# A change to a kernel

A Trainium2 kernel in raw Bass. Each change is traced through the code before it is run; then its result is given, and at the end why.

## The inputs

From the reference program:

~~~python
kernel_name = 'mk_gnn_resnorm_d4_gnn_r8_2c6a7d'
~~~

The reference program's inputs, by name, type and shape:

~~~text
x: float32 [12500, 32]
src: int32 [400000]
dst: int32 [400000]
edge_attr_2: float32 [400000, 2]
edge_attr_3: float32 [400000, 3]
edge_attr_5: float32 [400000, 5]
edge_weight: float32 [400000]
edge_weight1: float32 [400000, 1]
L0_gnn_W: float32 [6, 8, 8]
L1_gnn_weight: float32 [4, 4, 32, 32]
L2_gnn_g: float32 [32, 96]
L2_gnn_mu: float32 [3, 2]
L2_gnn_sigma: float32 [3, 2]
L2_gnn_root: float32 [32, 32]
L2_gnn_bias: float32 [32]
L3_gnn_w1: float32 [1, 64]
L3_gnn_b1: float32 [64]
L3_gnn_w2: float32 [64, 384]
L3_gnn_b2: float32 [384]
~~~

## The kernel

This version passes the check below. Parts that the changes do not touch are left out, as marked.

~~~python
import concourse.bass as bass
from concourse import mybir
from contextlib import ExitStack
import math
F32 = mybir.dt.float32
I32 = mybir.dt.int32
U32 = mybir.dt.uint32
ALU = mybir.AluOpType
ACT = mybir.ActivationFunctionType
AX = mybir.AxisListType
N, E = 12500, 400000
P = 128
TP = E // P
NP, NJ = 125, 100
T = 25
BODY = 5
IT = TP // (T * BODY)
NB, BL = 640, 625
LN_EPS = 1e-5
C3 = 0.5773502588272095
C6 = 0.40824830532073975
QA = 0.3162277638912201
QB = 0.18257418274879456
QC = 0.3651483654975891
PAD = 2000
NT1 = 3250
# ... lines 27 to 29 left out
    def __init__(self, h):
        self.h, self.base, self.inside, self.per = h, 0, 0, {}
class Val:
    def __init__(self, sem, base, const, loop, lag=0):
        self.sem, self.base, self.const, self.loop, self.lag = sem, base, const, loop, lag
    def before(self):
        return Val(self.sem, self.base, self.const, self.loop, self.lag + 1)
    def at(self, loop, i):
        if self.loop is None:
            return self.base + self.const
        per = self.loop.per[self.sem]
        if loop is self.loop:
            return i * per + (self.base + self.const - per * self.lag)
        return self.base + per * (self.loop.n - 1) + self.const
class Late:
    def __init__(self, found, key):
        self.found, self.key = found, key
    def vals(self):
        got = self.found[self.key]
        return [v.before() for v in (got if isinstance(got, list) else [got])]
class Loop:
    def __init__(self, n):
        self.n, self.ops, self.per = n, [], {}
class Plan:
    def __init__(self):
        self.ops, self.sems, self.loop = [], [], None
    def sem(self, h):
        s = Sem(h)
        self.sems.append(s)
        return s
    def inc(self, s, n):
        if self.loop:
            s.inside += n
            return Val(s, s.base, s.inside, self.loop)
        s.base += n
        return Val(s, s.base, 0, None)
    def op(self, eng, fn, waits=(), sem=None, n=1):
        v = self.inc(sem, n) if sem else None
        flat, todo = [], list(waits)
        while todo:
            w = todo.pop(0)
            if isinstance(w, (list, tuple)):
                todo = list(w) + todo
            elif w:
                flat.append(w)
        (self.loop.ops if self.loop else self.ops).append((eng, fn, flat, sem, n))
        return v
    def begin(self, n):
        self.loop = Loop(n)
    def end(self):
        L, self.loop = self.loop, None
        for s in self.sems:
            if s.inside:
                L.per[s] = s.inside
                s.base += L.n * s.inside
                s.inside = 0
        self.ops.append(L)
    def now_in(self, s):
        return Val(s, s.base, s.inside, self.loop)
    def now(self, s):
        return Val(s, s.base, 0, None)
    def emit(self, name, e):
        def one(o, loop, i):
            eng, fn, waits, sem, n = o
            if eng != name:
                return
            for w in waits:
                for v in (w.vals() if isinstance(w, Late) else [w]):
                    e.wait_ge(v.sem.h, v.at(loop, i))
                    if name == "sync" and loop is not None:
                        e.sem_inc(self.pool2.h, 1)
            if name == "gpsimd" and loop is not None and waits:
                e.sem_inc(self.pool.h, 1)
            ins = fn(e, i) if fn else None
# ... lines 104 to 115 left out
def gnn_kernel(nc, x, src, dst, ea2, ea3, ea5, ew, ew1, W0, W1, G2, MU, SG, ROOT, BIAS, w1, b1, w2, b2, out,
               begin=0, stages=9):
    ctx = ExitStack()
    with ctx:
        ctx.enter_context(nc.allow_non_contiguous_dma(reason="small strided loads of weights and block heads"))
        def sb(name, shape, dt=F32):
            return ctx.enter_context(nc.sbuf_tensor("s_" + name, shape, dt))
        pl = Plan()
        def sem(name):
            return pl.sem(ctx.enter_context(nc.semaphore("m_" + name)))
        def dram(name, shape, dt=F32):
            return nc.dram_tensor("d_" + name, shape, dt, kind="Internal").ap()
        scan_d = dram("scan", [E, 32])
# ... lines 129 to 132 left out
        pay_d = dram("pay", [P * NT1, 4], U32)
        til_d = dram("til", [NT1])
# ... lines 135 to 140 left out
        ta = sb("ta", [P, NJ * 32])
# ... lines 142 to 144 left out
        io125 = sb("io125", [P, 125])
# ... lines 146 to 151 left out
        mfix = sb("mfix", [P, P])
        ones = sb("ones", [P, P])
        fe = sb("fe", [P, 1], U32)
        tails = sb("tails", [P, 32])
        frow = sb("frow", [P, 32])
        cst = sb("cst", [P, 8])
# ... lines 158 to 162 left out
        ARENA = 34700
        arena = sb("arena", [P, ARENA])
        class Carve:
            def __init__(self):
                self.at = 0
            def __call__(self, n, dt=F32):
                o = self.at
                self.at += n
                assert self.at <= ARENA, self.at
                v = arena[:, o:o + n]
                return v if dt == F32 else v.bitcast(dt)
        psall = ctx.enter_context(nc.psum_tensor("psall", [P, 4096], F32))
        ps = [psall[:, 512 * i:512 * i + 512] for i in range(8)]
        dv, ac, pe, po = sem("dv"), sem("ac"), sem("pe"), sem("po")
        pl.pool = sem("idle")
        pl.pool2 = sem("idle2")
        s_ld = sem("ld")
        s_ld2 = sem("ld2")
        s_cp = sem("cp")
        s_fx = sem("fx")
        s_fi = sem("fi")
        s_st = [sem(f"st{i}") for i in range(2)]
        s_ix = [sem(f"ix{i}") for i in range(3)]
        s_at = [sem(f"at{i}") for i in range(3)]
        s_ng = sem("ng")
        s_dr = [sem(f"dr{i}") for i in range(3)]
        s_row = [sem(f"row{i}") for i in range(2)]
        s_out = sem("out")
        s_g = [[sem(f"g{l}_{i}") for i in range(3)] for l in range(4)]
        s_bg = [sem(f"bg{i}") for i in range(3)]
        s_sc = [sem(f"sc{i}") for i in range(2)]
        for eng, s in (("vector", dv), ("scalar", ac), ("tensor", pe), ("gpsimd", po)):
            pl.op(eng, None, sem=s, n=PAD)
        for s in s_row:
            pl.op("sync", None, sem=s, n=16)
        last = {}
        def V(fn, *waits):
            last["v"] = pl.op("vector", fn, [last.get("v"), *waits], dv)
            return last["v"]
        def A(fn, *waits):
            last["a"] = pl.op("scalar", fn, [last.get("a"), *waits], ac)
            return last["a"]
        def M(fn, *waits):
            return pl.op("tensor", fn, waits, pe)
        def G(fn, *waits):
            last["g"] = pl.op("gpsimd", fn, [last.get("g"), *waits], po)
            return last["g"]
        def D(s, fn, *waits, eng="sync"):
            return pl.op(eng, fn, waits, s, 16)
        def loop_begin(n):
            pl.begin(n)
            last["v0"], last["a0"] = last.pop("v", None), last.pop("a", None)
            for eng, s in (("vector", dv), ("scalar", ac)):
                pass
        def barrier():
            vals = [pl.now(s) for s in pl.sems if s.base]
            for eng in ("sync", "scalar", "vector", "tensor", "gpsimd"):
                pl.op(eng, None, vals)
        def bc(ap, dims):
            return ap.to_broadcast(dims)
        def memset(ap, v, *w):
            return V(lambda e, i: e.memset(ap, v), *w)
        x_v = x.rearrange("(p j) f -> p (j f)", p=NP)
        src_v = src.rearrange("(p t) -> p t", p=P)
        dst_v = dst.rearrange("(p t) -> p t", p=P)
        cv = Carve()
# ... lines 229 to 239 left out
        def small(dst_ap, src_ap):
            D(s_ix[2], lambda e, i: e.dma_start(dst_ap, src_ap), eng="scalar")
# ... lines 242 to 275 left out
        CEN = [-1.0, -0.333333283662796, 0.3333333730697632, 1.0]
# ... lines 277 to 280 left out
        cv = Carve()
# ... lines 282 to 302 left out
        rel = [None] * 6
# ... lines 304 to 314 left out
        v = memset(cst[0:1, 0:1], 0.0)
        D(s_ld, lambda e, i: e.dma_start(cle_d[1:N + 1].rearrange("(p j) -> p j", p=NP), cle[0:NP]), v)
        w = D(s_ld, lambda e, i: e.dma_start(cle_d[0:1].rearrange("(p j) -> p j", p=1), cst[0:1, 0:1]))
        w = D(s_ld2, lambda e, i: e.dma_start(prevc[0:NP], cle_d[0:N].rearrange("(p j) -> p j", p=NP)), w)
        V(lambda e, i: e.tensor_tensor(cnt[0:NP, :], cle[0:NP], prevc[0:NP], ALU.subtract), w)
        V(lambda e, i: e.tensor_scalar(rc[0:NP, :], cnt[0:NP, :], 1.0, None, ALU.max))
        V(lambda e, i: e.reciprocal(rc[0:NP, :], rc[0:NP, :]))
        V(lambda e, i: e.tensor_scalar(bcf[0:NP], cnt[0:NP, :], 0.0, float(2 * E), ALU.is_equal, ALU.mult))
        V(lambda e, i: e.scalar_tensor_tensor(out=bcf[0:NP], in0=cle[0:NP], scalar=-1.0, in1=bcf[0:NP],
                                              op0=ALU.add, op1=ALU.add))
        V(lambda e, i: e.tensor_copy(endi[0:NP, :], bcf[0:NP]))
        V(lambda e, i: e.tensor_tensor(sgg[:, :], sgg[:, :], sgg[:, :], ALU.mult))
        V(lambda e, i: e.tensor_scalar(sgg[:, :], sgg[:, :], 1e-15, None, ALU.add))
        V(lambda e, i: e.reciprocal(sgg[:, :], sgg[:, :]))
        for k in range(4):
            memset(cst[:, k:k + 1], CEN[k])
        barrier()
        def buckets():
            cv = Carve()
            pay = cv(4 * TP, U32)
            payf = pay.bitcast(F32)
            pv = pay.rearrange("p (t c) -> p t c", c=4)
            pf = payf.rearrange("p (t c) -> p t c", c=4)
            hi = cv(TP)
            wa = cv(TP)
            wi = cv(TP, I32)
            pos = cv(TP)
            adr = cv(TP, U32)
            io_i = cv(125, I32)
            hb_ = cv(625)
            tot, tls, cum, bst = cv(125), cv(125), cv(125), cv(125)
            tli = cv(125, I32)
            O = [cv(320).bitcast(BF16).rearrange("p (s b) -> p s b", s=5)[:, :, 0:125] for _ in range(5)]
            tm = cv(640).rearrange("p (s b) -> p s b", s=5)[:, :, 0:125]
            trib, ntrib, oneb = (cv(64).bitcast(BF16) for _ in range(3))
            zr = cv(512)
            l_s = D(s_ld, lambda e, i: e.dma_start(wi, src_v))
            g = G(lambda e, i: e.iota(io_i, [[1, 125]], base=0, channel_multiplier=0))
            V(lambda e, i: e.tensor_copy(io125[:, :], io_i), g)
            V(lambda e, i: e.tensor_copy(wa, wi), l_s)
            V(lambda e, i: e.tensor_scalar(hi, wa, 0.01, -0.495, ALU.mult, ALU.add))
            V(lambda e, i: e.tensor_scalar(hi, hi, 0.0, None, ALU.max))
            V(lambda e, i: e.tensor_copy(wi, hi))
            V(lambda e, i: e.tensor_copy(hi, wi))
            V(lambda e, i: e.scalar_tensor_tensor(out=wa, in0=hi, scalar=-100.0, in1=wa, op0=ALU.mult, op1=ALU.add))
            V(lambda e, i: e.tensor_scalar(pos, wa, 99.5, None, ALU.is_ge))
            V(lambda e, i: e.tensor_tensor(hi, hi, pos, ALU.add))
            V(lambda e, i: e.scalar_tensor_tensor(out=wa, in0=pos, scalar=-100.0, in1=wa, op0=ALU.mult, op1=ALU.add))
            V(lambda e, i: e.tensor_scalar(pos, wa, -0.5, None, ALU.is_le))
            V(lambda e, i: e.tensor_tensor(hi, hi, pos, ALU.subtract))
            v = V(lambda e, i: e.scalar_tensor_tensor(out=pf[:, :, 1], in0=pos, scalar=100.0, in1=wa, op0=ALU.mult, op1=ALU.add))
            l_d = D(s_ld, lambda e, i: e.dma_start(wi, dst_v), v)
            l_u = D(s_fx, lambda e, i: e.dma_start(pf[:, :, 2:4], ea2.rearrange("(p t) d -> p t d", p=P)), v)
            V(lambda e, i: e.tensor_copy(wa, wi), l_d)
            V(lambda e, i: e.tensor_scalar(wa, wa, 9.0, None, ALU.mult), l_u)
            for c, f in ((2, 3.0), (3, 1.0)):
                for k in (1, 2):
                    V(lambda e, i, c=c, k=k: e.tensor_scalar(pos, pf[:, :, c], CEN[k], None, ALU.is_ge))
                    V(lambda e, i, f=f: e.scalar_tensor_tensor(out=wa, in0=pos, scalar=f, in1=wa, op0=ALU.mult, op1=ALU.add))
            V(lambda e, i: e.tensor_copy(pv[:, :, 0], wa))
            V(lambda e, i: e.tensor_copy(trib, tri[:, :]))
            V(lambda e, i: e.tensor_scalar(ntrib, tri[:, :], -1.0, 1.0, ALU.mult, ALU.add))
            V(lambda e, i: e.memset(oneb, 1.0))
            v = memset(zr, 0.0)
            R5s = psall[:, 0:640].rearrange("p (s b) -> p s b", s=5)[:, :, 0:125]
            def both(lhsT, rhs, start, *w):
                M(lambda e, i: e.matmul(R5s[:, 0:4], lhsT, rhs[:, 0:4], start=start, stop=True, skip_group_check=True), *w)
                return M(lambda e, i: e.matmul(R5s[:, 4], lhsT, rhs[:, 4], start=start, stop=True, skip_group_check=True))
            M(lambda e, i: e.matmul(R5s[:, 0:4], ones[0:1, :], zr[0:1].rearrange("p (a b) -> p a b", a=4)[:, :, 0:125], start=True, stop=True, skip_group_check=True), v)
            M(lambda e, i: e.matmul(R5s[:, 4], ones[0:1, :], zr[0:1, 0:125], start=True, stop=True, skip_group_check=True))
            barrier()
            h5 = hi.rearrange("p (s t) -> p s t", s=5)
            p5 = pos.rearrange("p (s t) -> p s t", s=5)
            iob = io125[:, :].unsqueeze(1).to_broadcast([P, 5, 125])
            def onehot(k, *w):
                return pl.op("vector", lambda e, i, k=k: e.tensor_tensor(
                    O[k % 5], h5[:, :, bass.ds(i * 25 + k, 1)].to_broadcast([P, 5, 125]), iob, ALU.is_equal), w, dv)
            pl.begin(25)
            fin, rel, lastm = {}, {}, None
            for k in range(25):
                v = onehot(k, rel.get(k % 5) or Late(fin, k % 5))
                m = both(oneb, O[k % 5], False, v)
                rel[k % 5] = fin[k % 5] = m
            pl.end()
            V(lambda e, i: e.tensor_copy(hb_.rearrange("p (s b) -> p s b", s=5), R5s), m)
            hv = hb_.rearrange("p (s b) -> p s b", s=5)
            V(lambda e, i: e.tensor_reduce(tot, hv.rearrange("p s b -> p b s"), AX.X, ALU.add))
            V(lambda e, i: e.tensor_scalar(tot, tot, 127.0, None, ALU.add))
            V(lambda e, i: e.tensor_copy(tli, tot))
            V(lambda e, i: e.tensor_scalar(tli, tli, 7, None, ALU.arith_shift_right))
            V(lambda e, i: e.tensor_copy(tls, tli))
            memset(zr, 1.0)
            V(lambda e, i: e.tensor_tensor_scan(cum, zr[:, 0:125], tls, 0.0, ALU.mult, ALU.add))
            V(lambda e, i: e.tensor_tensor(bst, cum, tls, ALU.subtract))
            V(lambda e, i: e.tensor_scalar(bst, bst, 128.0, None, ALU.mult))
            for f in range(5):
                V(lambda e, i, f=f: e.tensor_tensor(tot, bst, hv[:, f], ALU.add))
                V(lambda e, i, f=f: e.tensor_copy(hv[:, f], bst))
                v = V(lambda e, i, f=f: e.tensor_copy(bst, tot))
            M(lambda e, i: e.matmul(R5s[:, 0:4], ones[0:1, :], hv[0:1, 0:4], start=True, stop=True, skip_group_check=True), v)
            m0 = M(lambda e, i: e.matmul(R5s[:, 4], ones[0:1, :], hv[0:1, 4], start=True, stop=True, skip_group_check=True))
            barrier()
            pl.begin(25)
            fin, rel = {}, {}
            for k in range(25):
                onehot(k, rel.get(k % 5) or Late(fin, k % 5))
                v = pl.now_in(dv)
                m = both(trib, O[k % 5], False, v)
                v = pl.op("vector", lambda e, i, k=k: e.tensor_tensor(tm, O[k % 5], R5s, ALU.mult),
                          [m, rel.get("tm") or Late(fin, "tm")], dv)
                v2 = pl.op("vector", lambda e, i, k=k: e.tensor_reduce(p5[:, :, bass.ds(i * 25 + k, 1)], tm, AX.X, ALU.add), [v], dv)
                rel["tm"] = fin["tm"] = v2
                m = both(ntrib, O[k % 5], False, v)
                rel[k % 5] = fin[k % 5] = m
            pl.end()
            barrier()
            V(lambda e, i: e.tensor_copy(wi, pos))
            V(lambda e, i: e.tensor_scalar(adr.bitcast(I32), wi, 7, None, ALU.arith_shift_right))
            V(lambda e, i: e.tensor_scalar(wi, wi, 127, None, ALU.bitwise_and))
            V(lambda e, i: e.tensor_copy(wa, adr.bitcast(I32)))
            V(lambda e, i: e.tensor_copy(pos, wi))
            V(lambda e, i: e.scalar_tensor_tensor(out=wa, in0=pos, scalar=float(NT1), in1=wa, op0=ALU.mult, op1=ALU.add))
            v = V(lambda e, i: e.tensor_copy(adr, wa))
            tid_i = io_i[:, 0:26]
            tid, cc = tot[:, 0:26], tls[:, 26:52]
            g = G(lambda e, i: e.iota(tid_i, [[1, 26]], base=0, channel_multiplier=26), v)
            m = M(lambda e, i: e.matmul(ps[2][0:125, 0:1], cum[0:1, :], ones[0:1, 0:1], start=True, stop=True), v)
            m = M(lambda e, i: e.matmul(ps[3][0:125, 0:1], tls[0:1, :], ones[0:1, 0:1], start=True, stop=True), m)
            V(lambda e, i: e.tensor_copy(tid[0:NP], tid_i[0:NP]), g)
            big = hi[0:NP, 0:26 * 25]
            V(lambda e, i: e.memset(cst[0:NP, 5:6], 0.0))
            for b in range(0, 125, 25):
                V(lambda e, i, b=b: e.tensor_tensor(
                    big.rearrange("p (t b) -> p t b", t=26), cum[0:NP, b:b + 25].unsqueeze(1).to_broadcast([NP, 26, 25]),
                    tid[0:NP].unsqueeze(2).to_broadcast([NP, 26, 25]), ALU.is_le))
                V(lambda e, i, b=b: e.tensor_reduce(bst[0:NP, 0:26], big.rearrange("p (t b) -> p t b", t=26), AX.X, ALU.add))
                if b == 0:
                    V(lambda e, i: e.tensor_copy(hb_[0:NP, 0:26], bst[0:NP, 0:26]))
                else:
                    v = V(lambda e, i: e.tensor_tensor(hb_[0:NP, 0:26], hb_[0:NP, 0:26], bst[0:NP, 0:26], ALU.add))
            w = D(s_ld, lambda e, i: e.dma_start(til_d.rearrange("(p j) -> p j", p=NP), hb_[0:NP, 0:26]), v)
            V(lambda e, i: e.tensor_scalar(mean[0:NP, 0:1], ps[3][0:NP, 0:1], 0.0, float(5 * E), ALU.is_equal, ALU.mult), m)
            V(lambda e, i: e.tensor_tensor(mean[0:NP, 0:1], ps[2][0:NP, 0:1], mean[0:NP, 0:1], ALU.add))
            V(lambda e, i: e.tensor_scalar(mean[0:NP, 0:1], mean[0:NP, 0:1], -1.0, None, ALU.add))
            V(lambda e, i: e.tensor_scalar(var[0:NP, :], io125[0:NP, 0:NJ], float(NT1), mean[0:NP, 0:1], ALU.mult, ALU.add))
            V(lambda e, i: e.tensor_copy(endb[0:NP, :], var[0:NP, :]))
            barrier()
            kc = arena[:, 4 * TP:4 * TP + NT1]
            w = D(s_ld, lambda e, i: e.dma_start(kc, til_d.rearrange("(o t) -> o t", o=1).to_broadcast([P, NT1])), w)
            V(lambda e, i: e.tensor_tensor(xr[:, 1:NT1], kc[:, 1:NT1], kc[:, 0:NT1 - 1], ALU.is_equal), w)
            memset(xr[:, 0:1], 0.0)
            iv = ta[:, 0:2600].rearrange("p (t c) -> p t c", c=4)
            memset(ta[:, 0:2600], 0.0)
            v = memset(iv[:, :, 1:2], -1.0)
            for q in range(5):
                w = D(s_fx, lambda e, i, q=q: e.dma_start(
                    pay_d.rearrange("(p t) c -> p (t c)", p=P)[:, 2600 * q:2600 * q + 2600], ta[:, 0:2600].bitcast(U32)), v)
            for t in range(TP):
                pl.op("gpsimd", lambda e, i, t=t: e.indirect_dma_start(
                    pay_d, bass.IndirectOffsetOnAxis(ap=adr[:, t:t + 1], axis=0), pay[:, 4 * t:4 * t + 4], None),
                    [w] if t == 0 else [], s_sc[t % 2], 16)
            barrier()
        def table(layer):
            cv = Carve()
            if layer == 3:
                st = cv(NJ * 48)
                sv = st[0:NP].rearrange("p (j c) -> p j c", c=48)
# ... lines 482 to 487 left out
                D(s_st[0], lambda e, i: e.dma_start(T3_d.rearrange("(p j) c -> p (j c)", p=NP), st[0:NP]), v)
                barrier()
                return
            C = {0: 128, 1: 512, 2: 128}[layer]
# ... lines 492 to 519 left out
            S = {0: 512, 1: 4608, 2: 384}[layer]
# ... lines 521 to 577 left out
        def edges(layer):
            cv = Carve()
            CW = {0: 128, 1: 128, 2: 96, 3: 48}[layer]
            tab = {0: T0_d, 1: T1_d, 2: T2_d, 3: T3_d}[layer]
            NG = 3
            gb = [cv(T * CW) for _ in range(NG)]
            idx = [cv(T, U32) for _ in range(3)]
            AW = {0: 9, 1: 4, 2: 2, 3: 3}[layer]
# ... lines 586 to 602 left out
            def tmp(n):
                o = off[0]
                off[0] += T * n
                assert off[0] <= sm.shape[1], off
                return sm[:, o:o + T * n].rearrange("p (t c) -> p t c", t=T)
            if layer == 3:
                HS = [cv(P * T), agg[:, :], xr[:, 0:P * T]]
# ... lines 610 to 613 left out
                YS = [cv(T * 20) for _ in range(3)]
# ... lines 615 to 621 left out
            elif layer == 1:
                B, e1, MK, PR, LH, W4, UU = tmp(8), tmp(4), tmp(6), tmp(12), tmp(4), tmp(4), tmp(2)
                OH = [cv(T * NJ) for _ in range(2)]
                MS = [cv(T * 32) for _ in range(2)]
            elif layer == 2:
                DF, GS = tmp(6), tmp(3)
            else:
                Rn, SQ, n2, qm = tmp(3), tmp(3), tmp(1), tmp(4)
                o_ = off[0]
                M0 = sm[:, o_:o_ + 640]
                pp = sm[:, o_ + 640:o_ + 1840]
            barrier()
            last.clear()
            def tv(c, o, w_):
                return c[:, o * T:(o + w_) * T].rearrange("p (t c) -> p t c", t=T)
            def b3(a, n):
                return a.unsqueeze(3).to_broadcast([P, a.shape[1], a.shape[2], n])
            def bm2(a, n):
                return a.unsqueeze(2).to_broadcast([P, a.shape[1], n, a.shape[2]])
            rel_now, rel_final = {}, {}
            def free(key):
                return rel_now.get(key) or Late(rel_final, key)
            def release(key, *v):
                rel_now[key] = rel_final[key] = list(v)
            def VV(fn, *w):
                last["v"] = pl.op("vector", fn, [last.get("v") or Late(rel_final, "lastv"), *w], dv)
                rel_final["lastv"] = [last["v"]]
                return last["v"]
            def VX(fn, *w):
                last["v"] = pl.op("vector", fn, list(w), dv)
                rel_final["lastv"] = [last["v"]]
                return last["v"]
            def AA(fn, *w):
                last["a"] = pl.op("scalar", fn, [last.get("a") or Late(rel_final, "lasta"), *w], ac)
                rel_final["lasta"] = [last["a"]]
                return last["a"]
            def GG(fn, *w):
                last["g"] = pl.op("gpsimd", fn, [last.get("g") or Late(rel_final, "lastg"), *w], po)
                rel_final["lastg"] = [last["g"]]
                return last["g"]
# ... lines 662 to 670 left out
            def ysl(sl):
                y = YS[sl].rearrange("p (t c) -> p t c", t=T)
                return y[:, :, 0:3], y[:, :, 3:8], y[:, :, 8:11], y[:, :, 11:20]
            def slot3(kk):
                return (kk % BODY) % 3
            def loads3(kk, first=False):
                sl = slot3(kk)
                off_ = (lambda i: 0) if first else (lambda i: i * (T * BODY) + kk * T)
                w_ = [] if first else [free(("y", sl)), free(("H1", sl))]
                ahead["at"] = D(s_at[sl], lambda e, i: e.dma_start(
                    at[sl], ea3_d[:, bass.ds(off_(i) * 3, T * 3)]), *w_)
                ahead["dr"] = D(s_dr[sl], lambda e, i: e.dma_start(
                    dr[sl][0:1].rearrange("o (p t) -> o p t", p=P),
                    ew_d.rearrange("(o p) t -> o p t", o=1)[:, :, bass.ds(off_(i), T)]), *w_)
            def R3(kk):
                a3 = at[slot3(kk)].rearrange("p (t d) -> p t d", d=3)
                VV(lambda e, i: e.tensor_tensor(SQ, a3, a3, ALU.mult), ahead["at"])
                v = VV(lambda e, i: e.tensor_reduce(n2, SQ, AX.X, ALU.add))
                ahead["n2"] = AA(lambda e, i: e.activation(n2, n2, ACT.Sqrt), v)
            def Y3(kk):
# ... lines 691 to 702 left out
                X_, Y_, Z_ = (Rn[:, :, c:c + 1].to_broadcast([P, T, 2]) for c in range(3))
# ... lines 704 to 716 left out
            def H3(kk, part=range(7)):
                nonlocal hb
                sl = slot3(kk)
                HP = P * T
# ... lines 721 to 733 left out
            RS = [g % 3 for g in range(24)] + [1]
# ... lines 735 to 764 left out
            def chunk(k):
# ... lines 766 to 769 left out
                def tt(i, k=k):
                    return i * (T * BODY) + k * T
# ... lines 772 to 777 left out
                if layer == 0:
                    for o, w_, a_ in ((0, 1, ew1), (1, 3, ea3), (4, 5, ea5)):
                        va = D(s_at[s], lambda e, i, s=s, tt=tt, o=o, w_=w_, a_=a_: e.dma_start(
                            at[s][:, o * T:(o + w_) * T], a_.rearrange("(p t) d -> p (t d)", p=P)[:, bass.ds(tt(i) * w_, T * w_)]),
                            free(("g", s)))
                elif layer == 2:
                    va = D(s_at[s], lambda e, i, s=s, tt=tt: e.dma_start(
                        at[s], ea2.rearrange("(p t) d -> p (t d)", p=P)[:, bass.ds(tt(i) * 2, T * 2)]), free(("g", s)))
                elif layer == 3:
                    loads3(k + 1)
                for t in range(T):
                    vg = pl.op("gpsimd", lambda e, i, s=s, t=t: e.indirect_dma_start(
                        gb[s][:, t * CW:(t + 1) * CW], None, tab,
                        bass.IndirectOffsetOnAxis(ap=at[s].bitcast(U32)[:, 4 * t:4 * t + 1] if layer == 1 else idx[s][:, t:t + 1], axis=0)),
                        [vi, free(("g", s))] if t == 0 else [], s_g[layer][s], 16)
                am = AA(lambda e, i, s2=s2, tt=tt: e.activation(
                    mrv[s2][:, :, 1:T + 1], msk[:, bass.ds(tt(i), T)].unsqueeze(1).to_broadcast([P, 32, T]), ACT.Copy),
                    free(("scan", s2)))
                S = sit[s2]
                if layer == 0:
                    a0, a1, a2 = tv(att, 0, 1), tv(att, 1, 3), tv(att, 4, 5)
                    w7 = work[:, 0:7 * T * 24].rearrange("p (m t c) -> p m t c", m=7, t=T)
                    w4 = work[:, 7 * T * 24:].rearrange("p (t u m) -> p t u m", t=T, u=8)
                    VV(lambda e, i: e.tensor_copy(s1x[:, :, 0:3], a1), va)
                    VV(lambda e, i: e.tensor_copy(s1x[:, :, 3:5], a1[:, :, 0:2]))
                    VV(lambda e, i: e.tensor_scalar(sn, s1x[:, :, 2:5], -1.0, None, ALU.mult))
                    for o0, st_, f in ((2, 4, 0), (1, 2, 1), (5, 2, 3)):
# ... lines 805 to 871 left out
                elif layer == 2:
                    a2 = att.rearrange("p (t d) -> p t d", d=2)
                    DV = DF.rearrange("p t (k d) -> p t k d", k=3)
# ... lines 875 to 888 left out
                else:
# ... lines 890 to 894 left out
                    FX = g0[:, :, 8:48].rearrange("p t (v c) -> p t v c", c=5)
# ... lines 896 to 899 left out
                    GG(lambda e, i: e.tensor_scalar(Gt[0], FX[:, :, :, 0:3], N1 * C3 * Y0, None, ALU.mult), vg, free(("G", sl)))
# ... lines 901 to 959 left out
                ar_ = AA(lambda e, i, s2=s2: e.activation(
                    row[s2][0:np_].rearrange("p (t f) -> p t f", t=T), sov[s2][0:np_, :, 1:T + 1].rearrange("p f t -> p t f"), ACT.Copy),
                    vs, prow)
                release(("so", s2), ar_)
                vr = D(s_row[s2], lambda e, i, s2=s2, tt=tt: e.dma_start(
                    scan_d[0:np_ * tp_, :].rearrange("(p t) f -> p (t f)", p=np_)[:, bass.ds(tt(i) * 32, T * 32)], row[s2][0:np_]), ar_, eng="scalar")
                release(("row", s2), vr)
            for k in range(BODY):
                chunk(k)
            pl.end()
            last.clear()
            barrier()
            w = None
            if layer != 1:
                v = V(lambda e, i: e.tensor_copy(tails[:, :].unsqueeze(2), sov[(BODY - 1) % 2][:, :, T:T + 1]))
                m = M(lambda e, i: e.matmul(ps[0][:, 0:32], mfix[:, :], tails[:, :], start=True, stop=True), v)
                w = pl.op("gpsimd", lambda e, i: e.indirect_dma_start(
                    frow[:, :], None, scan_d, bass.IndirectOffsetOnAxis(ap=fe[:, 0:1], axis=0)), [], s_fi, 16)
                v = V(lambda e, i: e.tensor_tensor(frow[:, :], frow[:, :], ps[0][:, 0:32], ALU.add), m, w)
                w = pl.op("gpsimd", lambda e, i: e.indirect_dma_start(
                    scan_d, bass.IndirectOffsetOnAxis(ap=fe[:, 0:1], axis=0), frow[:, :], None), [v], s_fi, 16)
            v = memset(agg[0:NP, :], 0.0)
            for j in range(NJ):
                w = pl.op("gpsimd", lambda e, i, j=j: e.indirect_dma_start(
                    agg[0:NP, 32 * j:32 * j + 32], None, scan_d,
                    bass.IndirectOffsetOnAxis(ap=(endb if layer == 1 else endi)[0:NP, j:j + 1], axis=0), bounds_check=E - 1, oob_is_err=False),
                    [v, w] if j == 0 else [], s_ng, 16)
            r3 = lambda a: a[0:NP, :].rearrange("p (j c) -> p j c", c=32)
            bj = lambda a: a[0:NP, :].unsqueeze(2).to_broadcast([NP, NJ, 32])
            if layer == 2:
                V(lambda e, i: e.tensor_tensor(r3(agg), r3(agg), bj(rc), ALU.mult), w)
                V(lambda e, i: e.tensor_tensor(xs[0:NP, :], agg[0:NP, :], xr[0:NP, 0:NJ * 32], ALU.add))
            else:
                V(lambda e, i: e.tensor_tensor(xs[0:NP, :], xs[0:NP, :], agg[0:NP, :], ALU.add), w)
            V(lambda e, i: e.tensor_reduce(mean[0:NP, :], r3(xs), AX.X, ALU.add))
            V(lambda e, i: e.tensor_scalar(mean[0:NP, :], mean[0:NP, :], 1.0 / 32, None, ALU.mult))
            V(lambda e, i: e.tensor_tensor(r3(xs), r3(xs), bj(mean), ALU.subtract))
            V(lambda e, i: e.tensor_tensor(ta[0:NP, :], xs[0:NP, :], xs[0:NP, :], ALU.mult))
            V(lambda e, i: e.tensor_reduce(var[0:NP, :], r3(ta), AX.X, ALU.add))
            v = V(lambda e, i: e.tensor_scalar(var[0:NP, :], var[0:NP, :], 1.0 / 32, LN_EPS, ALU.mult, ALU.add))
            a = A(lambda e, i: e.activation(sd[0:NP, :], var[0:NP, :], ACT.Sqrt), v)
            V(lambda e, i: e.reciprocal(sd[0:NP, :], sd[0:NP, :]), a)
            v = V(lambda e, i: e.tensor_tensor(r3(xs), r3(xs), bj(sd), ALU.mult))
            if layer == 3 or stages == layer:
                D(s_out, lambda e, i: e.dma_start(out.rearrange("(p j) f -> p (j f)", p=NP), xs[0:NP, :]), v)
            barrier()
        for layer in range(begin, 4):
            if layer == 1:
                buckets()
            table(layer)
            edges(layer)
            if stages == layer:
                break
        blk_ = ctx.enter_context(nc.Block())
        for name in ("sync", "scalar", "vector", "tensor", "gpsimd"):
            def run(e, name=name):
                pl.emit(name, e)
            {"sync": blk_.sync, "scalar": blk_.scalar, "vector": blk_.vector, "tensor": blk_.tensor,
             "gpsimd": blk_.gpsimd}[name](run)
_INS = ["x", "src", "dst", "edge_attr_2", "edge_attr_3", "edge_attr_5", "edge_weight", "edge_weight1", "L0_gnn_W",
        "L1_gnn_weight", "L2_gnn_g", "L2_gnn_mu", "L2_gnn_sigma", "L2_gnn_root", "L2_gnn_bias", "L3_gnn_w1",
        "L3_gnn_b1", "L3_gnn_w2", "L3_gnn_b2"]
def kernel(**inputs):
# ... lines 1023 to 1027 left out
    for name in _INS:
        a = _np.ascontiguousarray(inputs[name])
        arrays[f"in_{name}"] = a
        args.append(nc.dram_tensor(f"in_{name}", a.shape, mybir.dt.from_np(a.dtype), kind="ExternalInput").ap())
    args.append(nc.dram_tensor("out_x", (N, 32), F32, kind="ExternalOutput").ap())
# ... lines 1033 to 1036 left out
~~~

## The check

Each version is built for the chip and then run in the instruction-level simulator with its race detector on. The run must end, and the outputs must be finite and agree with the reference within bounds. A version can fail by a data race, a semaphore race, a deadlock, NaN or inf, wrong values, a read of memory that it has not written, or a refusal by the build. The simulator fills memory that was never written with NaN and refuses most reads of bytes that still belong to an earlier tile.

## Change 1, to the kernel above

~~~diff
--- before.py
+++ after.py
@@ -190,10 +190,10 @@
         s_out = sem("out")
         s_g = [[sem(f"g{l}_{i}") for i in range(3)] for l in range(4)]
         s_bg = [sem(f"bg{i}") for i in range(3)]
-        s_sc = [sem(f"sc{i}") for i in range(2)]
+        s_sc = [sem(f"sc{i}") for i in range(5)]
         for eng, s in (("vector", dv), ("scalar", ac), ("tensor", pe), ("gpsimd", po)):
             pl.op(eng, None, sem=s, n=PAD)
-        for s in s_row:
+        for s in s_row + s_sc:
             pl.op("sync", None, sem=s, n=16)
         last = {}
         def V(fn, *waits):
@@ -329,25 +329,27 @@
         for k in range(4):
             memset(cst[:, k:k + 1], CEN[k])
         barrier()
-        def buckets():
+        TOP = ARENA - 9400
+        ct = Carve()
+        ct.at = TOP
+        hi, lo = ct(TP), ct(TP)
+        O = [ct(320).bitcast(BF16).rearrange("p (s b) -> p s b", s=5)[:, :, 0:125] for _ in range(5)]
+        tm = ct(640).rearrange("p (s b) -> p s b", s=5)[:, :, 0:125]
+        trib, ntrib, oneb = (ct(64).bitcast(BF16) for _ in range(3))
+        zr = ct(640)
+        h5 = hi.rearrange("p (s t) -> p s t", s=5)
+        iob = io125[:, :].unsqueeze(1).to_broadcast([P, 5, 125])
+        R5s = psall[:, 0:640].rearrange("p (s b) -> p s b", s=5)[:, :, 0:125]
+        def both(lhsT, rhs, start, *w):
+            M(lambda e, i: e.matmul(R5s[:, 0:4], lhsT, rhs[:, 0:4], start=start, stop=True, skip_group_check=True), *w)
+            return M(lambda e, i: e.matmul(R5s[:, 4], lhsT, rhs[:, 4], start=start, stop=True, skip_group_check=True))
+        def onehot(k, sl):
+            return lambda e, i: e.tensor_tensor(
+                O[sl], h5[:, :, bass.ds(i * 25 + k, 1)].to_broadcast([P, 5, 125]), iob, ALU.is_equal)
+        def split_src():
             cv = Carve()
-            pay = cv(4 * TP, U32)
-            payf = pay.bitcast(F32)
-            pv = pay.rearrange("p (t c) -> p t c", c=4)
-            pf = payf.rearrange("p (t c) -> p t c", c=4)
-            hi = cv(TP)
-            wa = cv(TP)
-            wi = cv(TP, I32)
-            pos = cv(TP)
-            adr = cv(TP, U32)
-            io_i = cv(125, I32)
-            hb_ = cv(625)
-            tot, tls, cum, bst = cv(125), cv(125), cv(125), cv(125)
-            tli = cv(125, I32)
-            O = [cv(320).bitcast(BF16).rearrange("p (s b) -> p s b", s=5)[:, :, 0:125] for _ in range(5)]
-            tm = cv(640).rearrange("p (s b) -> p s b", s=5)[:, :, 0:125]
-            trib, ntrib, oneb = (cv(64).bitcast(BF16) for _ in range(3))
-            zr = cv(512)
+            cv.at = 4000
+            wa, wi, pos, io_i = cv(TP), cv(TP, I32), cv(TP), cv(125, I32)
             l_s = D(s_ld, lambda e, i: e.dma_start(wi, src_v))
             g = G(lambda e, i: e.iota(io_i, [[1, 125]], base=0, channel_multiplier=0))
             V(lambda e, i: e.tensor_copy(io125[:, :], io_i), g)
@@ -362,41 +364,47 @@
             V(lambda e, i: e.scalar_tensor_tensor(out=wa, in0=pos, scalar=-100.0, in1=wa, op0=ALU.mult, op1=ALU.add))
             V(lambda e, i: e.tensor_scalar(pos, wa, -0.5, None, ALU.is_le))
             V(lambda e, i: e.tensor_tensor(hi, hi, pos, ALU.subtract))
-            v = V(lambda e, i: e.scalar_tensor_tensor(out=pf[:, :, 1], in0=pos, scalar=100.0, in1=wa, op0=ALU.mult, op1=ALU.add))
-            l_d = D(s_ld, lambda e, i: e.dma_start(wi, dst_v), v)
-            l_u = D(s_fx, lambda e, i: e.dma_start(pf[:, :, 2:4], ea2.rearrange("(p t) d -> p t d", p=P)), v)
-            V(lambda e, i: e.tensor_copy(wa, wi), l_d)
-            V(lambda e, i: e.tensor_scalar(wa, wa, 9.0, None, ALU.mult), l_u)
-            for c, f in ((2, 3.0), (3, 1.0)):
-                for k in (1, 2):
-                    V(lambda e, i, c=c, k=k: e.tensor_scalar(pos, pf[:, :, c], CEN[k], None, ALU.is_ge))
-                    V(lambda e, i, f=f: e.scalar_tensor_tensor(out=wa, in0=pos, scalar=f, in1=wa, op0=ALU.mult, op1=ALU.add))
-            V(lambda e, i: e.tensor_copy(pv[:, :, 0], wa))
+            V(lambda e, i: e.scalar_tensor_tensor(out=lo, in0=pos, scalar=100.0, in1=wa, op0=ALU.mult, op1=ALU.add))
             V(lambda e, i: e.tensor_copy(trib, tri[:, :]))
             V(lambda e, i: e.tensor_scalar(ntrib, tri[:, :], -1.0, 1.0, ALU.mult, ALU.add))
             V(lambda e, i: e.memset(oneb, 1.0))
-            v = memset(zr, 0.0)
-            R5s = psall[:, 0:640].rearrange("p (s b) -> p s b", s=5)[:, :, 0:125]
-            def both(lhsT, rhs, start, *w):
-                M(lambda e, i: e.matmul(R5s[:, 0:4], lhsT, rhs[:, 0:4], start=start, stop=True, skip_group_check=True), *w)
-                return M(lambda e, i: e.matmul(R5s[:, 4], lhsT, rhs[:, 4], start=start, stop=True, skip_group_check=True))
-            M(lambda e, i: e.matmul(R5s[:, 0:4], ones[0:1, :], zr[0:1].rearrange("p (a b) -> p a b", a=4)[:, :, 0:125], start=True, stop=True, skip_group_check=True), v)
-            M(lambda e, i: e.matmul(R5s[:, 4], ones[0:1, :], zr[0:1, 0:125], start=True, stop=True, skip_group_check=True))
+            memset(zr, 0.0)
             barrier()
-            h5 = hi.rearrange("p (s t) -> p s t", s=5)
-            p5 = pos.rearrange("p (s t) -> p s t", s=5)
-            iob = io125[:, :].unsqueeze(1).to_broadcast([P, 5, 125])
-            def onehot(k, *w):
-                return pl.op("vector", lambda e, i, k=k: e.tensor_tensor(
-                    O[k % 5], h5[:, :, bass.ds(i * 25 + k, 1)].to_broadcast([P, 5, 125]), iob, ALU.is_equal), w, dv)
-            pl.begin(25)
-            fin, rel, lastm = {}, {}, None
-            for k in range(25):
-                v = onehot(k, rel.get(k % 5) or Late(fin, k % 5))
-                m = both(oneb, O[k % 5], False, v)
-                rel[k % 5] = fin[k % 5] = m
-            pl.end()
-            V(lambda e, i: e.tensor_copy(hb_.rearrange("p (s b) -> p s b", s=5), R5s), m)
+        def buckets():
+            cv = Carve()
+            wa = cv(TP)
+            wi = cv(TP, I32)
+            pos = cv(TP)
+            uu = cv(2 * TP)
+            kc = cv(NT1)
+            hb_ = cv(625)
+            tot, tls, cum, bst = cv(125), cv(125), cv(125), cv(125)
+            tid_i, tid = cv(26, I32), cv(26)
+            tli = cv(125, I32)
+            big = cv(26 * 25)[0:NP]
+            pq = [cv(25) for _ in range(5)]
+            pi = [cv(25, I32) for _ in range(5)]
+            pa = [cv(25) for _ in range(5)]
+            adr = [cv(25, U32) for _ in range(5)]
+            pay = [cv(100, U32) for _ in range(5)]
+            assert cv.at <= TOP
+            uv = uu.rearrange("p (t d) -> p t d", d=2)
+            l_d = D(s_ld, lambda e, i: e.dma_start(wi, dst_v))
+            l_u = D(s_fx, lambda e, i: e.dma_start(uu, ea2.rearrange("(p t) d -> p (t d)", p=P)))
+            g = G(lambda e, i: e.iota(tid_i, [[1, 26]], base=0, channel_multiplier=26))
+            iv = ta[:, 0:2600].rearrange("p (t c) -> p t c", c=4)
+            memset(ta[:, 0:2600], 0.0)
+            v = memset(iv[:, :, 1:2], -1.0)
+            for q in range(5):
+                D(s_fx, lambda e, i, q=q: e.dma_start(
+                    pay_d.rearrange("(p t) c -> p (t c)", p=P)[:, 2600 * q:2600 * q + 2600], ta[:, 0:2600].bitcast(U32)), v)
+            V(lambda e, i: e.tensor_copy(wa, wi), l_d)
+            V(lambda e, i: e.tensor_scalar(wa, wa, 9.0, None, ALU.mult), l_u)
+            for c, f in ((0, 3.0), (1, 1.0)):
+                for k in (1, 2):
+                    V(lambda e, i, c=c, k=k: e.tensor_scalar(pos, uv[:, :, c], CEN[k], None, ALU.is_ge))
+                    V(lambda e, i, f=f: e.scalar_tensor_tensor(out=wa, in0=pos, scalar=f, in1=wa, op0=ALU.mult, op1=ALU.add))
+            V(lambda e, i: e.tensor_copy(hb_.rearrange("p (s b) -> p s b", s=5), R5s))
             hv = hb_.rearrange("p (s b) -> p s b", s=5)
             V(lambda e, i: e.tensor_reduce(tot, hv.rearrange("p s b -> p b s"), AX.X, ALU.add))
             V(lambda e, i: e.tensor_scalar(tot, tot, 127.0, None, ALU.add))
@@ -411,38 +419,54 @@
                 V(lambda e, i, f=f: e.tensor_tensor(tot, bst, hv[:, f], ALU.add))
                 V(lambda e, i, f=f: e.tensor_copy(hv[:, f], bst))
                 v = V(lambda e, i, f=f: e.tensor_copy(bst, tot))
-            M(lambda e, i: e.matmul(R5s[:, 0:4], ones[0:1, :], hv[0:1, 0:4], start=True, stop=True, skip_group_check=True), v)
-            m0 = M(lambda e, i: e.matmul(R5s[:, 4], ones[0:1, :], hv[0:1, 4], start=True, stop=True, skip_group_check=True))
+            both(ones[0:1, :], hv[0:1], True, v)
             barrier()
+            last.clear()
+            q5 = lambda a: a.rearrange("p (s t) -> p s t", s=5)
+            r5, l5 = q5(wa), q5(lo)
+            u5 = uu.rearrange("p (s t d) -> p s t d", s=5, d=2)
             pl.begin(25)
             fin, rel = {}, {}
-            for k in range(25):
-                onehot(k, rel.get(k % 5) or Late(fin, k % 5))
-                v = pl.now_in(dv)
-                m = both(trib, O[k % 5], False, v)
-                v = pl.op("vector", lambda e, i, k=k: e.tensor_tensor(tm, O[k % 5], R5s, ALU.mult),
-                          [m, rel.get("tm") or Late(fin, "tm")], dv)
-                v2 = pl.op("vector", lambda e, i, k=k: e.tensor_reduce(p5[:, :, bass.ds(i * 25 + k, 1)], tm, AX.X, ALU.add), [v], dv)
-                rel["tm"] = fin["tm"] = v2
-                m = both(ntrib, O[k % 5], False, v)
-                rel[k % 5] = fin[k % 5] = m
+            def VL(fn, *w):
+                rel["v"] = fin["v"] = pl.op("vector", fn, w, dv)
+                return rel["v"]
+            for j in range(5):
+                sc = Late(fin, ("sc", j))
+                py = pay[j].rearrange("p (s t c) -> p s t c", s=5, c=4)
+                pf = pay[j].bitcast(F32).rearrange("p (s t c) -> p s t c", s=5, c=4)
+                pw, pu = q5(pq[j]), pi[j]
+                for q in range(5):
+                    k = 5 * j + q
+                    v = VL(onehot(k, k % 5), rel.get(k % 5) or Late(fin, k % 5))
+                    m = both(trib, O[k % 5], False, v)
+                    v = VL(lambda e, i, k=k: e.tensor_tensor(tm, O[k % 5], R5s, ALU.mult), m, rel.get("tm") or Late(fin, "tm"))
+                    rel["tm"] = fin["tm"] = VL(lambda e, i, pw=pw, q=q: e.tensor_reduce(pw[:, :, q:q + 1], tm, AX.X, ALU.add), v)
+                    m = both(ntrib, O[k % 5], False, v)
+                    rel[k % 5] = fin[k % 5] = m
+                dy = lambda a, j=j: (lambda i: a[:, :, bass.ds(i * 25 + 5 * j, 5)])
+                row_, lo_ = dy(r5), dy(l5)
+                VL(lambda e, i, py=py, row_=row_: e.tensor_copy(py[:, :, :, 0], row_(i)), sc)
+                at_, ai = adr[j], adr[j].bitcast(I32)
+                v = VL(lambda e, i, j=j: e.tensor_copy(pi[j], pq[j]), rel["tm"])
+                VL(lambda e, i, j=j, ai=ai: e.tensor_scalar(ai, pi[j], 7, None, ALU.arith_shift_right), v)
+                v = VL(lambda e, i, j=j: e.tensor_scalar(pi[j], pi[j], 127, None, ALU.bitwise_and), v)
+                VL(lambda e, i, j=j, ai=ai: e.tensor_copy(pa[j], ai), v)
+                v = VL(lambda e, i, j=j: e.tensor_copy(pq[j], pi[j]), v)
+                v = VL(lambda e, i, j=j: e.scalar_tensor_tensor(out=pa[j], in0=pq[j], scalar=float(NT1), in1=pa[j], op0=ALU.mult, op1=ALU.add), v)
+                v = VL(lambda e, i, j=j: e.tensor_copy(adr[j], pa[j]), v)
+                pl.op("scalar", lambda e, i, pf=pf, lo_=lo_: e.activation(pf[:, :, :, 1], lo_(i), ACT.Copy), [sc], ac)
+                a = pl.op("scalar", lambda e, i, pf=pf, j=j: e.activation(
+                    pf[:, :, :, 2:4], u5[:, :, bass.ds(i * 25 + 5 * j, 5), :], ACT.Copy), [], ac)
+                for t in range(25):
+                    w = pl.op("gpsimd", lambda e, i, t=t, j=j: e.indirect_dma_start(
+                        pay_d, bass.IndirectOffsetOnAxis(ap=adr[j][:, t:t + 1], axis=0), pay[j][:, 4 * t:4 * t + 4], None),
+                        [v, a] if t == 0 else [], s_sc[j], 16)
+                fin[("sc", j)] = w
             pl.end()
-            barrier()
-            V(lambda e, i: e.tensor_copy(wi, pos))
-            V(lambda e, i: e.tensor_scalar(adr.bitcast(I32), wi, 7, None, ALU.arith_shift_right))
-            V(lambda e, i: e.tensor_scalar(wi, wi, 127, None, ALU.bitwise_and))
-            V(lambda e, i: e.tensor_copy(wa, adr.bitcast(I32)))
-            V(lambda e, i: e.tensor_copy(pos, wi))
-            V(lambda e, i: e.scalar_tensor_tensor(out=wa, in0=pos, scalar=float(NT1), in1=wa, op0=ALU.mult, op1=ALU.add))
-            v = V(lambda e, i: e.tensor_copy(adr, wa))
-            tid_i = io_i[:, 0:26]
-            tid, cc = tot[:, 0:26], tls[:, 26:52]
-            g = G(lambda e, i: e.iota(tid_i, [[1, 26]], base=0, channel_multiplier=26), v)
-            m = M(lambda e, i: e.matmul(ps[2][0:125, 0:1], cum[0:1, :], ones[0:1, 0:1], start=True, stop=True), v)
+            last["v"] = rel["v"]
+            m = M(lambda e, i: e.matmul(ps[2][0:125, 0:1], cum[0:1, :], ones[0:1, 0:1], start=True, stop=True), last["v"])
             m = M(lambda e, i: e.matmul(ps[3][0:125, 0:1], tls[0:1, :], ones[0:1, 0:1], start=True, stop=True), m)
             V(lambda e, i: e.tensor_copy(tid[0:NP], tid_i[0:NP]), g)
-            big = hi[0:NP, 0:26 * 25]
-            V(lambda e, i: e.memset(cst[0:NP, 5:6], 0.0))
             for b in range(0, 125, 25):
                 V(lambda e, i, b=b: e.tensor_tensor(
                     big.rearrange("p (t b) -> p t b", t=26), cum[0:NP, b:b + 25].unsqueeze(1).to_broadcast([NP, 26, 25]),
@@ -458,21 +482,9 @@
             V(lambda e, i: e.tensor_scalar(mean[0:NP, 0:1], mean[0:NP, 0:1], -1.0, None, ALU.add))
             V(lambda e, i: e.tensor_scalar(var[0:NP, :], io125[0:NP, 0:NJ], float(NT1), mean[0:NP, 0:1], ALU.mult, ALU.add))
             V(lambda e, i: e.tensor_copy(endb[0:NP, :], var[0:NP, :]))
-            barrier()
-            kc = arena[:, 4 * TP:4 * TP + NT1]
-            w = D(s_ld, lambda e, i: e.dma_start(kc, til_d.rearrange("(o t) -> o t", o=1).to_broadcast([P, NT1])), w)
+            w = D(s_ld2, lambda e, i: e.dma_start(kc, til_d.rearrange("(o t) -> o t", o=1).to_broadcast([P, NT1])), w)
             V(lambda e, i: e.tensor_tensor(xr[:, 1:NT1], kc[:, 1:NT1], kc[:, 0:NT1 - 1], ALU.is_equal), w)
             memset(xr[:, 0:1], 0.0)
-            iv = ta[:, 0:2600].rearrange("p (t c) -> p t c", c=4)
-            memset(ta[:, 0:2600], 0.0)
-            v = memset(iv[:, :, 1:2], -1.0)
-            for q in range(5):
-                w = D(s_fx, lambda e, i, q=q: e.dma_start(
-                    pay_d.rearrange("(p t) c -> p (t c)", p=P)[:, 2600 * q:2600 * q + 2600], ta[:, 0:2600].bitcast(U32)), v)
-            for t in range(TP):
-                pl.op("gpsimd", lambda e, i, t=t: e.indirect_dma_start(
-                    pay_d, bass.IndirectOffsetOnAxis(ap=adr[:, t:t + 1], axis=0), pay[:, 4 * t:4 * t + 4], None),
-                    [w] if t == 0 else [], s_sc[t % 2], 16)
             barrier()
         def table(layer):
             cv = Carve()
@@ -630,6 +642,9 @@
                 o_ = off[0]
                 M0 = sm[:, o_:o_ + 640]
                 pp = sm[:, o_ + 640:o_ + 1840]
+            if layer == 0:
+                assert cv.at <= TOP, cv.at
+                both(ones[0:1, :], zr[0:1].rearrange("p (a b) -> p a b", a=5)[:, :, 0:125], True)
             barrier()
             last.clear()
             def tv(c, o, w_):
@@ -795,6 +810,9 @@
                     free(("scan", s2)))
                 S = sit[s2]
                 if layer == 0:
+                    for q in range(5):
+                        v = VX(onehot(5 * k + q, q), free(("count", q)))
+                        release(("count", q), both(oneb, O[q], False, v))
                     a0, a1, a2 = tv(att, 0, 1), tv(att, 1, 3), tv(att, 4, 5)
                     w7 = work[:, 0:7 * T * 24].rearrange("p (m t c) -> p m t c", m=7, t=T)
                     w4 = work[:, 7 * T * 24:].rearrange("p (t u m) -> p t u m", t=T, u=8)
@@ -972,10 +990,10 @@
             w = None
             if layer != 1:
                 v = V(lambda e, i: e.tensor_copy(tails[:, :].unsqueeze(2), sov[(BODY - 1) % 2][:, :, T:T + 1]))
-                m = M(lambda e, i: e.matmul(ps[0][:, 0:32], mfix[:, :], tails[:, :], start=True, stop=True), v)
+                m = M(lambda e, i: e.matmul(ps[7][:, 0:32], mfix[:, :], tails[:, :], start=True, stop=True), v)
                 w = pl.op("gpsimd", lambda e, i: e.indirect_dma_start(
                     frow[:, :], None, scan_d, bass.IndirectOffsetOnAxis(ap=fe[:, 0:1], axis=0)), [], s_fi, 16)
-                v = V(lambda e, i: e.tensor_tensor(frow[:, :], frow[:, :], ps[0][:, 0:32], ALU.add), m, w)
+                v = V(lambda e, i: e.tensor_tensor(frow[:, :], frow[:, :], ps[7][:, 0:32], ALU.add), m, w)
                 w = pl.op("gpsimd", lambda e, i: e.indirect_dma_start(
                     scan_d, bass.IndirectOffsetOnAxis(ap=fe[:, 0:1], axis=0), frow[:, :], None), [v], s_fi, 16)
             v = memset(agg[0:NP, :], 0.0)
@@ -1004,6 +1022,8 @@
                 D(s_out, lambda e, i: e.dma_start(out.rearrange("(p j) f -> p (j f)", p=NP), xs[0:NP, :]), v)
             barrier()
         for layer in range(begin, 4):
+            if layer == 0:
+                split_src()
             if layer == 1:
                 buckets()
             table(layer)
~~~

### Trace

1. The diff, in order.
   - `s_sc` grows from 2 to 5 semaphores, and each gets a 16 from `sync` at the start.
   - `TOP = ARENA - 9400` carves `hi, lo, O, tm, trib, ntrib, oneb, zr` at the top of the arena. `both` and `onehot` become shared.
   - `split_src` is new. It loads `src`, writes `hi`, `lo`, `io125`, and works from arena word 4000.
   - `buckets` has a new carve. `l_d`, `l_u` and the five fills of `pay_d` are issued at its start.
   - The rank loop now also builds `pay[j]` and `adr[j]` and scatters on `s_sc[j]`.
   - The tail puts `kc` on `s_ld2`, and two barriers are gone.
   - `edges(0)` zeroes `R5s` and counts inside `chunk`.
   - The tail correction moves from `ps[0]` to `ps[7]`.
   - `split_src()` is called at layer 0.

2. Space at the top. 3125+3125 = 6250; five `O` of 320 give 7850; `tm` gives 8490; three of 64 give 8682; `zr` gives 9322, below 9400. `buckets` takes 9375 + 6250 + 3250 = 18875, then 625, 500, 52, 125, 650 and 1000, so 21827 words against `TOP` = 25300. `split_src` ends at 4000 + 9500 = 13500. `edges(0)` has `assert cv.at <= TOP`. Most of `table` is left out, so its reach cannot be totalled here.

3. Who writes the operands of `onehot` before `edges(0)` reads them? `hi`, `io125`, `oneb` and `zr` are written in `split_src`, which ends in `barrier()`. For `R5s`, s = 0..3 lie in columns 0..508 (bank 0) and s = 4 in 512..636 (bank 1), so each matmul stays in one bank, 500 and 125 columns. `zr` at 640 words splits as 5 of 128. The `start=True` pair zeroes both banks and sets their bits, and the later `start=False` matmuls add.

4. Counting indices: `onehot(5 * k + q, q)` reads column `i*25 + 5k + q`. Trip 0 reads 0..24, trip 12 reads 300..324, trip 24 reads 600..624; all 625 columns are covered. `O[q]` is rewritten after `free(("count", q))`, the previous matmul pair on that slot; at trip 0 the lagged value is at most the pre-loop count. `VX` does not wait on earlier vector work, but it touches only `O[q]`, and the next `VV` waits for its later `dv` count. Whether the left-out layer-0 lines use banks 0 or 1 cannot be seen; the shift to `ps[7]` keeps the counts alive through the tail.

5. Is `pay[j]` overwritten while scatters still read it? Each trip adds 25×16 = 400 to `s_sc[j]`, starting from 16. The lagged wait is 16 at trip 0, 4816 at trip 12 and 9616 at trip 24, the full total of earlier trips. Vector waits for `sc` at the copy into `py`, before writing `adr[j]`; scalar waits for it on its first copy, and its second copy follows on the same queue. The scatters wait for `v` and `a`. This holds.

6. Vector chain on `pi[j]`: the shift and the `bitwise_and` both wait for the copy into `pi[j]`. The `and` overwrites what the shift reads without waiting for the shift. Could the write overtake the read? The Trainium skill describes the vector queue as strict FIFO, with stale data demonstrated for read-after-write. Here the later op writes behind an earlier read, at the same positions, so a stale value is unlikely, but no wait or drain orders the two. `pa` and `pq` have waits for their reads of new data.

7. Now the start of `buckets`, semaphore by semaphore. `l_d` is alone on `s_ld`. On `s_fx` there is first `l_u = D(s_fx, ... e.dma_start(uu, ea2...))` with no waits, then five fills `D(s_fx, ... pay_d...[2600 * q:2600 * q + 2600], ta...)` that wait only for `v`, the memset of `iv`. Take the count on entry as B. `l_u` stands for B+16, and the fills bring the total to B+96.

8. The wait on `l_u` is in `V(lambda e, i: e.tensor_scalar(wa, wa, 9.0, None, ALU.mult), l_u)`, that is, `s_fx` ≥ B+16. Is every fill held back until `l_u` has landed, or until this wait has passed? The two `memset`s come before it in vector order, so `v` is reached with neither `l_d` nor `l_u` done. `sync` then issues the fills. No line makes them wait for `l_u` or for the `tensor_scalar`. So up to six transfers are in flight on one semaphore, while a wait asks for 16 of 96.

9. Could the shared `sync` queue close this? The Trainium skill's DMA engine page says completion is not FIFO per issuing engine. It also says that two DMAs in flight sharing a semaphore let a wait pass on the later one's early increments. `l_u` moves 3.2 MB and each fill about 1.3 MB, so they overlap for long. B+16 can be met by increments of a fill while part of `uu` is still missing; the `is_ge` ops on `uv` would then read unfinished bytes.

10. How did the earlier version avoid it? There `l_u` was also on `s_fx`, but the fills stood after several `barrier()`s, so `l_u` was alone in flight when its wait ran. Moving the fills to the front removed that separation. The later barrier waits for the full B+96, so the scatters into `pay_d` remain ordered behind the fills; only the partial wait is exposed.

11. Tail: `kc` on `s_ld2` waits for `w`, the write of `til_d`, so the round trip is ordered. `last["v"] = rel["v"]` resolves to the final trip outside the loop. `ps[2]` and `ps[3]` are outside banks 0 and 1. `endb` and `xr` follow the vector chain and the closing barrier.

12. Ranking: space, indices, the scatter ring and PSUM accumulation hold on the printed lines. The one fault is the wait for B+16 on `s_fx`, which fills not ordered with it can also satisfy. The overlap follows from the issue order on any usual schedule, and a race detector would meet it at the start of layer 1, before any output can be compared. The unordered read of `uu` is its consequence, so a semaphore race is the forecast.

Verdict before the run: it fails with a semaphore race (chance of passing: 12 in 100).

### Result

The version failed with a semaphore race.

~~~text
SemaphoreRace: DVE (I-9474) waits for semaphore $109 m_fx >= 272, which can be met by SP (I-533) (incremented it to 272) and also by SP (I-543) (incremented it to 352): on hardware the wait may pass after either.
~~~

## Trying a fix

Steps 7 to 9 found this fault. With B = 256, `l_u` stands for 272 and the fifth fill brings `m_fx` to 352: SP (I-533) and SP (I-543). DVE (I-9474) is the `tensor_scalar` waiting for `l_u`. That load needs a semaphore without the fills; `s_ld2` is idle until `kc`.

~~~diff
--- before.py
+++ after.py
@@ -391,5 +391,5 @@
             uv = uu.rearrange("p (t d) -> p t d", d=2)
             l_d = D(s_ld, lambda e, i: e.dma_start(wi, dst_v))
-            l_u = D(s_fx, lambda e, i: e.dma_start(uu, ea2.rearrange("(p t) d -> p (t d)", p=P)))
+            l_u = D(s_ld2, lambda e, i: e.dma_start(uu, ea2.rearrange("(p t) d -> p (t d)", p=P)))
             g = G(lambda e, i: e.iota(tid_i, [[1, 26]], base=0, channel_multiplier=26))
             iv = ta[:, 0:2600].rearrange("p (t c) -> p t c", c=4)
~~~

The wait for `l_u` now counts `s_ld2` alone, and the fills keep `s_fx`, whose total the barrier waits for. `kc` also uses `s_ld2`, but it waits for the write of `til_d`, which follows the vector chain past the wait for `l_u`; its increment is therefore ordered later. No space or total changes. The remaining risk is a fault hidden behind this stop, in the rank loop, its vector reuse of `pi[j]`, or left-out lines that touch banks 0 and 1. Chance of passing: 77 in 100.

The patched version stopped with an error in the simulator.

~~~text
RuntimeError: Attempt to update semaphore #141 m_sc0 in software dma but it must start at 0 and instead its value is 16
~~~

### A second try, on top of the first

The first fault is gone: the message now names `m_sc0`, so the wait for `l_u` is no longer the stop. The second fault was hidden behind it. The change's line `for s in s_row + s_sc` lets `sync` add 16 to each `s_sc` at the start, but its users are software DMAs issued by `gpsimd`, and the first must find 0. `s_row` may keep its 16, since its DMA is issued by `scalar`. All five `s_sc` have the slip. The ring's lagged wait at trip 0 is base + 400 - 400, that is, the base itself; this try keeps a base of 16, but a software DMA must supply it. There are five fills and five such semaphores: issued by `gpsimd` with `s_sc[q]`, each fill supplies one 16, and the barrier waits for it before the ring starts.

~~~diff
--- before.py
+++ after.py
@@ -194,5 +194,5 @@
         for eng, s in (("vector", dv), ("scalar", ac), ("tensor", pe), ("gpsimd", po)):
             pl.op(eng, None, sem=s, n=PAD)
-        for s in s_row + s_sc:
+        for s in s_row:
             pl.op("sync", None, sem=s, n=16)
         last = {}
@@ -397,6 +397,6 @@
             v = memset(iv[:, :, 1:2], -1.0)
             for q in range(5):
-                D(s_fx, lambda e, i, q=q: e.dma_start(
-                    pay_d.rearrange("(p t) c -> p (t c)", p=P)[:, 2600 * q:2600 * q + 2600], ta[:, 0:2600].bitcast(U32)), v)
+                D(s_sc[q], lambda e, i, q=q: e.dma_start(
+                    pay_d.rearrange("(p t) c -> p (t c)", p=P)[:, 2600 * q:2600 * q + 2600], ta[:, 0:2600].bitcast(U32)), v, eng="gpsimd")
             V(lambda e, i: e.tensor_copy(wa, wi), l_d)
             V(lambda e, i: e.tensor_scalar(wa, wa, 9.0, None, ALU.mult), l_u)
~~~

Each `s_sc` now starts at 0, reaches 16 by its fill and keeps the ring's arithmetic: 16 at trip 0, 9616 at trip 24, 10016 at the end. The barrier counts the fills, so `pay_d` is filled before any scatter. Both sides are 4-byte U32, so no cast arises. New is a plain copy of 128 rows on the `gpsimd` queue. The rank loop and its payload have not yet been shown correct, which remains the larger risk. Chance of passing: 76 in 100.

The patched version passed the check.

The pass confirms that the two patches together cure the race and the refused start; it was not run on a chip, and no run tested either hunk of the second patch alone. With the fills off `s_fx`, whether `l_u` still has to be on `s_ld2` was not tested either. Whether the ring needs a base of 16 was not tested. The fills can still overlap `l_u`, but now take the `gpsimd` queue. "No space or total changes" is false: the first patch moved 16 from the total of `s_fx` to that of `s_ld2`.

## Why change 1 failed

The first rule is the message's: a wait that a second increment can also meet is a race, when that increment is ordered neither after the wait nor after the increments that the wait counts. In the passing kernel four `barrier()` calls stood between the wait on `l_u` and the fills.

The second rule is that a semaphore must be 0 when a software DMA first uses it; the simulator's refusal states it, and the Trainium skill's DMA page asks for 0 at the first DMA use. Before the change nothing incremented `s_sc` ahead of the scatters, so they found 0. The check accepts the 16 given to `s_row`, whose DMAs `scalar` issues.

The missing order could harm a chip: as step 9 explains, early increments of a fill can let the wait pass, so `uv` could be read before `uu` has landed. What a chip does with a count that starts at 16 was not run.

The trace in hindsight. The forecast of a semaphore race was right, and steps 7 and 8 decided it. Step 9 gave the hardware reason, and step 10 correctly named the barriers that had kept the fills away.

The trace missed the second fault. Step 5 took the 16 from `sync` as a sound start for `s_sc` and said "This holds", and step 12 called the wait on `s_fx` "The one fault". The waits of 16, 4816 and 9616 recount correctly and stay the same in the patched version, but there the first 16 comes from a fill issued by `gpsimd`. Step 3 also overstates its `start=True` pair: it writes zeros and sets bits only in the 625 columns that the counts use, not in the whole of both banks.

Step 2 left the reach of `table` open, and step 4 the banks of the left-out layer-0 lines. The patched version keeps the carve and the counting and passes, so under this check those doubts are settled.

To carry over. When a change moves DMAs earlier, list every transfer on their semaphore and check, for each partial wait on it, that every increment it does not count is ordered after the wait or after the increments that it counts. One queue does not order completions, so a barrier that used to stand between them may have been the only protection. When a change gives a semaphore a starting count, check also which kind of DMA uses it first: a software DMA has to find it at 0.
